# A change to a kernel

A Trainium2 kernel in raw Bass. Each change is traced through the code before it is run; then its result is given, and at the end why.

## The inputs

From the reference program:

~~~python
kernel_name = 'mk_xattn_ffn_d2_seqx_r8_df4a0a'
~~~

The reference program's inputs, by name, type and shape:

~~~text
x: float32 [64, 64, 128]
ctx_768: float32 [64, 64, 96]
mask_BxS_bf1: bool [64, 64]
mask_BxS2_bf1: bool [64, 64]
L0_xattn_Wq: float32 [128, 128]
L0_xattn_Wk: float32 [96, 128]
L0_xattn_Wv: float32 [96, 128]
L0_xattn_W_film_in: float32 [128, 256]
L0_xattn_b_film_in: float32 [256]
L0_xattn_W_film_out: float32 [128, 256]
L0_xattn_b_film_out: float32 [256]
L0_xattn_g_norm_in: float32 [128]
L0_xattn_b_norm_in: float32 [128]
L0_xattn_g_norm_out: float32 [128]
L0_xattn_b_norm_out: float32 [128]
L0_xattn_g_ffn: float32 [128]
L0_xattn_b_ffn: float32 [128]
L0_xattn_W1: float32 [128, 512]
L0_xattn_b1: float32 [512]
L0_xattn_W2: float32 [512, 128]
L0_xattn_b2: float32 [128]
L0_xattn_log_dt: float32 [128]
L0_xattn_A_re: float32 [128, 64]
L0_xattn_A_im: float32 [128, 64]
L0_xattn_C_re: float32 [128, 64]
L0_xattn_C_im: float32 [128, 64]
L0_xattn_D_skip: float32 [128]
L0_xattn_mod_gate: float32 []
L0_ffn_rw1: float32 [128, 512]
L0_ffn_rb1: float32 [512]
L0_ffn_rw2: float32 [512, 8]
L0_ffn_rb2: float32 [8]
L0_ffn_ew1: float32 [8, 128, 512]
L0_ffn_eb1: float32 [8, 512]
L0_ffn_ew2: float32 [8, 512, 128]
L0_ffn_eb2: float32 [8, 128]
L1_xattn_Wq: float32 [128, 128]
L1_xattn_bq: float32 [128]
L1_xattn_Wk: float32 [96, 128]
L1_xattn_bk: float32 [128]
L1_xattn_Wv: float32 [96, 128]
L1_xattn_bv: float32 [128]
L1_xattn_Wo: float32 [128, 128]
L1_xattn_bo: float32 [128]
L1_xattn_scale: float32 [1]
L1_ffn_Wg: float32 [8, 128]
L1_ffn_W1: float32 [8, 256, 128]
L1_ffn_b1: float32 [8, 256]
L1_ffn_A1: float32 [8, 16, 128]
L1_ffn_B1: float32 [8, 256, 16]
L1_ffn_W2: float32 [8, 128, 256]
L1_ffn_b2: float32 [8, 128]
L1_ffn_A2: float32 [8, 16, 256]
L1_ffn_B2: float32 [8, 128, 16]
L1_ffn_W3: float32 [8, 256, 128]
L1_ffn_b3: float32 [8, 256]
L1_ffn_A3: float32 [8, 16, 128]
L1_ffn_B3: float32 [8, 256, 16]
~~~

## The kernel

This version passes the check below. Parts that the changes do not touch are left out, as marked.

~~~python
from contextlib import ExitStack
import numpy as np
import concourse.bass as bass
from concourse import mybir
F32 = mybir.dt.float32
U8 = mybir.dt.uint8
I32 = mybir.dt.int32
U32 = mybir.dt.uint32
F32R = mybir.dt.float32r
ALU = mybir.AluOpType
ACT = mybir.ActivationFunctionType
AX = mybir.AxisListType
P = 128
B, T, D = 64, 64, 128
DC = 96
NT = B * T // P
TB = 4
NBLK = NT // TB
# ... lines 19 to 23 left out
NE = 8
# ... lines 25 to 27 left out
STILE = 256
NTILE = 2 * B * T // STILE + NE - 1
SROWS = (NE - 1) * B * T + NTILE * STILE
SPARE = 2 * B * T
ROW = D + 2
# ... lines 33 to 47 left out
    def did(self, ins):
        ins.then_inc(self.sem, 1)
        self.n += 1
    def wait(self):
        self.eng.wait_ge(self.sem, self.n)
    def then(self, ins):
        self.did(ins)
        self.wait()
# ... lines 56 to 66 left out
    def did(self, ins):
        ins.then_inc(self.sem, 1)
        self.n += 1
        return self.n
    def wait(self, n):
        self.eng.wait_ge(self.sem, n)
class Chip:
    def __init__(self, nc, ctx):
        self.nc, self.ctx = nc, ctx
        self.own, self.before = [], []
    def sb(self, name, shape, dt=F32, ctx=None):
        return (ctx or self.ctx).enter_context(self.nc.sbuf_tensor(name, shape, dt))
    def ps(self, name, shape, ctx, dt=F32):
        return ctx.enter_context(self.nc.psum_tensor(name, shape, dt))
    def sem(self, name):
        self.own.append(self.nc.alloc_semaphore(name=name))
        return self.own[-1]
    def end_phase(self, by=None):
# ... lines 85 to 88 left out
        self.own, self.before = [], self.own
class Tile:
    def __init__(self, t, k, j, fixed):
        self.t, self.k, self.j, self.fixed = t, k, j, fixed
    def by(self, d):
        q = self.j + d
        return Tile(self.t + d, self.k + q // 2, q % 2, self.fixed)
    def real(self):
        return not self.fixed or 0 <= self.t < NT
# ... lines 98 to 105 left out
def march(slot, first, last):
    for t in range(first, last):
        slot(Tile(t, t // 2, t % 2, True))
def after(eng, sem, n):
    if not isinstance(n, int) or n > 0:
        eng.wait_ge(sem, n)
def wide(ap, shape):
    return ap.to_broadcast(shape)
# ... lines 114 to 122 left out
    step.then(pool.tensor_scalar(v, w["mv"][:, :, 1], EPS, None, ALU.add))
    n = v.shape[1]
    pool.tensor_tensor(r, v, w["half"][:, 0:n], ALU.pow).then_inc(done, 1)
def normalise_block(dve, out, src, w):
    for k in range(TB):
        m = dve.tensor_scalar(out[:, k, :], src[:, k, :], w["mv"][:, k, 0:1], w["rstd"][:, k:k + 1], ALU.subtract, ALU.mult)
    return m
class Fold:
    NC = HE // P
    DEPTH = 3
    def __init__(self, C, A, G, ctx):
        self.A, self.G = A, G
        NC = self.NC
# ... lines 136 to 150 left out
    def sync(self, sp):
        A, NC = self.A, self.NC
        def part(dst, src):
            sp.dma_start(dst, src).then_inc(self.s["factors"], 16)
            self.factors += 16
# ... lines 156 to 178 left out
    def turn(self, pe, e):
        after(pe, self.s["bt2_sb"], 1)
        after(pe, self.s["bt_sb"], e)
        pe.transpose(self.pst[:, 2, :], self.br[:, e, :], self.G.ident[:]).then_inc(self.s["bt"], 1)
    def product(self, pe, e):
        b, j, NC, ident = e % self.DEPTH, e % 2, self.NC, self.G.ident
# ... lines 185 to 203 left out
    def keep_turned(self, act, e):
        act.wait_ge(self.s["bt"], e + 1)
        after(act, self.s["w1"], e - 1)
        act.activation(self.bt[e % 2][:], self.pst[:, 2, :], ACT.Copy).then_inc(self.s["bt_sb"], 1)
    def keep_weights(self, act, e):
        G = self.G
# ... lines 210 to 229 left out
        st = C.sb("st", [P, NT, 6], ctx=ctx)
        w = {n: C.sb("w_" + n, [P, NT] + k, ctx=ctx) for n, k in (("mv", [2]), ("v", []), ("a", []), ("rstd", []))}
        shift = C.sb("shift", [P, NT], ctx=ctx)
        w2 = {"mv": C.sb("w_mv2", [P, NT, 2], ctx=ctx), "v": C.sb("w_v2", [P, NT], ctx=ctx), "a": w["a"], "rstd": G.rstd2, "half": G.half}
# ... lines 234 to 287 left out
                step = Steps(pool, s["step"])
# ... lines 289 to 291 left out
                step.then(pool.tensor_tensor(shift[:], w["mv"][:, :, 0], w["rstd"][:], ALU.mult))
                pool.tensor_scalar(shift[:], shift[:], -1.0, None, ALU.mult).then_inc(s["shift"], 1)
                var2 = w2["mv"][:, :, 1]
                step.then(pool.tensor_tensor(var2, w["rstd"][:], w["rstd"][:], ALU.mult))
                step.then(pool.tensor_tensor(var2, var2, w["mv"][:, :, 1], ALU.mult))
# ... lines 297 to 461 left out
        xf, cf = two("xf", [D, P]), two("cf", [DC, P])
# ... lines 463 to 469 left out
        pss = [C.ps(f"pss{j}", [P, 512], ctx) for j in range(2)]
# ... lines 471 to 728 left out
        ln = [{n: C.sb(f"comb_{n}{j}", [P, TB] + k, ctx=ctx) for n, k in (("st", [6]), ("mv", [2]), ("v", []), ("rstd", []))} | {"half": G.half}
              for j in range(2)]
# ... lines 731 to 734 left out
        def tiles(b):
            return slice(b * TB, (b + 1) * TB)
# ... lines 737 to 791 left out
    full = [P, NT, NE]
    e, idx = w["e"], w["idx"]
    for k in range(2):
        oh = w["oh"][k]
# ... lines 796 to 810 left out
         "oh": [C.sb(tag + f"oh{k}", [P, NT, NE], ctx=ctx) for k in range(2)],
         "p": C.sb(tag + "p", [P, 2, NT], ctx=ctx)}
    return w
def first_mlp_and_router(nc, C, A, G):
# ... lines 815 to 817 left out
    with ExitStack() as ctx:
# ... lines 819 to 823 left out
        xs, xf, xf1 = two("mlp_xs", [P, TB, D]), two("mlp_xf", [D, TB * P]), two("rt_xf", [D, TB * P])
        hs, rs = two("mlp_hs", [P, NH, TB * P]), two("rt_rs", [P, NH, TB * P])
        nb = C.sb("mlp_nb", [P, TB, D], ctx=ctx)
        st = [{n: C.sb(f"mlp_ln{q}_{n}", sh, ctx=ctx) for n, sh in (("st", [P, TB, 6]), ("mv", [P, TB, 2]), ("v", [P, TB]),
               ("a", [P, TB]), ("rstd", [P, TB]))} | {"half": G.half} for q in range(3)]
        lg = C.sb("rt_lg", [P, NT, NE], ctx=ctx)
        sel = C.sb("rt_sel", [P, NT, NE], ctx=ctx)
        run = [C.sb(f"rt_run{k}", [P, NT, NE], ctx=ctx) for k in range(2)]
# ... lines 832 to 836 left out
        slot, high, low = (C.sb("rt_" + n, [P, NI], ctx=ctx) for n in ("slot", "high", "low"))
# ... lines 838 to 843 left out
        part = C.sb("rt_part", [P, P], ctx=ctx)
        row = [m[:].rearrange("p c n -> p (c n)").rearrange("p (i r) -> p i r", r=P) for m in (*hs, *rs)]
# ... lines 846 to 849 left out
        psl = psh[0][:].rearrange("p (a n e) -> p a n e", a=2, n=NT)
# ... lines 851 to 855 left out
        var, root = ([C.sem(f"mlp_{n}{q}") for q in range(3)] for n in ("var", "root"))
# ... lines 857 to 859 left out
        with nc.Block() as block:
            @block.sync
            def _(sp):
# ... lines 863 to 868 left out
                slots = G.slots.rearrange("(i p k) w -> p i k w", p=P, k=STILE // P)
                for i in range(SROWS // STILE):
                    sp.dma_start(slots[:, i, :, :], unfilled[:]).then_inc(s["emptied"], 16)
                rows = G.rows.rearrange("(p t) d -> p t d", p=P)
# ... lines 873 to 879 left out
            def _(pool):
# ... lines 881 to 892 left out
                for t in range(-2, NBLK + 1):
# ... lines 894 to 897 left out
                    if blk(t + 2):
                        rows = slice((t + 2) * TB, (t + 3) * TB)
# ... lines 900 to 966 left out
            def _(act):
                act.preload_act_table(ACT.Gelu)
                for t in range(-1, NBLK + 3):
                    if blk(t + 1):
                        act.wait_ge(s["turned"], t + 2)
                        act.activation(xf[(t + 1) % 2][:], pst[:], ACT.Identity, scale=G.vec[:, gv:gv + 1],
                                       bias=G.vec[:, bv:bv + 1]).then_inc(s["xf"], 1)
# ... lines 974 to 1034 left out
                step.then(dve.tensor_tensor(sel[:], w["oh"][0][:], w["oh"][1][:], ALU.add))
# ... lines 1036 to 1043 left out
                dve.sem_inc(s["sel"], 1)
# ... lines 1045 to 1078 left out
def first_experts(nc, C, A, G):
    eb1 = VEC["L0_ffn_eb1"][0]
    S = CAP // P
    with ExitStack() as ctx:
        w1 = [C.sb(f"ew1{j}", [D, HID], ctx=ctx) for j in range(2)]
        w2 = [C.sb(f"ew2{j}", [P, 4, D], ctx=ctx) for j in range(2)]
        AHEAD = 4
# ... lines 1086 to 1097 left out
        rows = [C.sem(f"ex_rows_loaded{j}") for j in range(AHEAD)]
        kept = [C.sem(f"ex_kept{j}") for j in range(2)]
        with nc.Block() as block:
# ... lines 1101 to 1127 left out
            def _(pool):
                def fetch(e):
                    after(pool, s["turned"], e - AHEAD + 1)
                    for k in range(S):
                        pool.indirect_dma_start(xr[e % AHEAD][:, k, :], None, G.rows,
                                                bass.IndirectOffsetOnAxis(ap=G.source[:, S * e + k:S * e + k + 1], axis=0)
                                                ).then_inc(rows[e % AHEAD], 16)
# ... lines 1135 to 1147 left out
            def _(pe):
                def turn(e):
                    pe.wait_ge(rows[e % AHEAD], (e // AHEAD + 1) * S * 16)
                    after(pe, s["turned_sb"], e)
                    for k in range(S):
                        mm = pe.transpose(pst[:, k * P:(k + 1) * P], xr[e % AHEAD][:, k, :], G.ident[:])
                    mm.then_inc(s["turned"], 1)
                turn(0)
                for e in range(NE):
                    j = e % 2
                    pe.wait_ge(loaded[j], (e // 2 + 1) * 32)
                    pe.wait_ge(s["turned_sb"], e + 1)
# ... lines 1160 to 1174 left out
            def _(act):
                act.preload_act_table(ACT.Relu)
                for e in range(NE):
                    after(act, s["y"], e - 1)
                    for c in range(4):
                        act.wait_ge(h_ps[c], e + 1)
                        v = eb1 + 4 * e + c
                        act.activation(hs[e % 2][:, c, :], psh[c][:], ACT.Relu, bias=G.vec[:, v:v + 1]).then_inc(h_sb[c], 1)
            @block.vector
            def _(dve):
                def keep_rows(e):
                    j = e % 2
                    dve.wait_ge(s["y"], e + 1)
                    after(dve, kept[j], e // 2 * S * 16)
                    dve.tensor_copy(ys[j][:], psy[j][:]).then_inc(s["y_sb"], 1)
                dve.memset(G.moe["bd"][:], 0.0).then_inc(s["zero"], 1)
                dve.memset(G.moe["gs"][:], 0.0)
                for e in range(NE):
                    dve.wait_ge(s["turned"], e + 1)
                    dve.tensor_copy(xt[e % 2][:], pst[:]).then_inc(s["turned_sb"], 1)
# ... lines 1195 to 1197 left out
def second_attention_and_router(nc, C, A, G):
    bqi, bki, bvi = (VEC["L1_xattn_" + n][0] for n in ("bq", "bk", "bv"))
    HG = 4
    NP = H1 // 2
    NB = 3
    with ExitStack() as ctx:
        def two(name, shape, dt=F32):
            return [C.sb(f"a1_{name}{j}", shape, dt, ctx=ctx) for j in range(2)]
        wq, wk, wv, wo, bo, sca = (G.att[n] for n in ("wq", "wk", "wv", "wo", "bo", "scale"))
        gs, bd, wg, wgt = (G.moe[n] for n in ("gs", "bd", "wg", "wgt"))
        cst = C.sb("a1_const", [P, D], ctx=ctx)
        cols = C.sb("r2_cols", [P, NE], ctx=ctx)
# ... lines 1210 to 1212 left out
        ones = C.sb("a1_ones", [P, 2, 2, 2, DH1], ctx=ctx)
        vb = two("vb", [P, 2 * NP * 32])
        qt, kr, kb = two("qt", [P, P]), two("kr", [P, P]), two("kb", [P, 2, HG, T])
        mx, dd, pp = two("mx", [P, H1]), two("dd", [P, H1, T]), two("pp", [P, H1, T])
        pt = two("pt", [P, NP, P])
        rt, of = two("rt", [P, P]), two("of", [P, P])
        xf = two("xf", [D, P])
        rb = [C.sb(f"r2_rows{j}", [P, 2, TB, ROW], ctx=ctx) for j in range(NB)]
        full = {n: C.sb("r2_" + n, [P, NT] + k, ctx=ctx) for n, k in (
            ("st", [6]), ("mv", [2]), ("v", []), ("nm", []), ("rstd", []), ("shift", []), ("mc", [NE]), ("lg", [NE]), ("e", [NE]), ("idx", []),
            ("m0", []), ("m1", []), ("d", []), ("q", []), ("sel", [NE]), ("pos", [NE]))}
        gate = C.sb("r2_gate", [P, 2, NT], ctx=ctx)
        oh, prod = C.sb("r2_oh", [P, NBLK, 2, TB, NE], ctx=ctx), C.sb("r2_prod", [P, NBLK, 2, TB, NE], ctx=ctx)
        gx = [C.sb(f"r2_gx{k}", [P, NBLK, TB, NE], ctx=ctx) for k in range(2)]
        slotf, slot = (C.sb("r2_slot" + n, [P, NBLK, 2, TB], dt, ctx=ctx) for n, dt in (("f", F32), ("u", U32)))
        run = C.sb("r2_run", [P, NT + 1, NE], ctx=ctx)
        first = C.sb("r2_first", [P, NE], ctx=ctx)
        home_i = C.sb("r2_home", [P, 2, NT], I32, ctx=ctx)
        tile_i, tile_f = C.sb("r2_tile_i", [P, NTILE], I32, ctx=ctx), C.sb("r2_tile_f", [P, NTILE], ctx=ctx)
        n_t = [C.sb(f"r2_tiles{j}", [P, NE], ctx=ctx) for j in range(2)]
        past, begun = (C.sb("r2_" + n, [P, NTILE, NE - 1], ctx=ctx) for n in ("past", "begun"))
        exp_of, exp_at = (C.sb("r2_" + n, [P, NTILE], ctx=ctx) for n in ("of", "at"))
        gt = C.sb("r2_gt", [P, NBLK, P], ctx=ctx)
        psx = C.ps("a1_psx", [P, 512], ctx)
        pss = [C.ps(f"a1_pss{h}", [P, 2, 512], ctx) for h in range(2)]
        psp = [C.ps(f"a1_psp{h}", [P, 4, P], ctx) for h in range(2)]
# ... lines 1239 to 1245 stand in the diff
        r = {n: C.sem("r2_" + n) for n in (
            "iota", "wg_ps", "wgt", "xf", "logits", "lg", "var", "root", "rows", "d", "exp", "sel", "ranks", "pos", "counted",
            "slot", "gs", "gturned", "gt", "bias", "bias_sum", "dve")}
        sent = [C.sem(f"r2_sent{j}") for j in range(NB)]
        def vb_rows(j, odd):
            whole = vb[j][:]
            return bass.AP(whole.tensor, whole.offset + T * odd * whole.ap[0][0] + DH1 * odd,
                           [[whole.ap[0][0], T], [64, NP], [48, 2], [1, DH1]])
        def tiles(b):
            return slice(b * TB, (b + 1) * TB)
        def part(b):
            return {k: m[:, tiles(b)] for k, m in full.items()} | {"half": G.half}
# ... lines 1258 to 1266 stand in the diff
                step = Steps(pool, s["pool"])
                step.then(pool.memset(m4[:], 1.0))
                for g in range(4):
                    rows = m4[32 * g:32 * g + 32, :]
                    step.then(pool.affine_select(out=rows, in_=rows, compare_op=ALU.is_ge, fill=0.0,
                                                 base=0, pattern=[[-DH1, HG]], channel_multiplier=1))
                    step.then(pool.affine_select(out=rows, in_=rows, compare_op=ALU.is_ge, fill=0.0,
# ... lines 1274 to 1282 left out
                pool.iota(home_i[:], pattern=[[B * T, 2], [1, NT]], base=0, channel_multiplier=NT).then_inc(r["iota"], 1)
                pool.iota(tile_i[:], pattern=[[1, NTILE]], base=0, channel_multiplier=0).then_inc(r["iota"], 1)
                pool.wait_ge(s["ready"], 1)
                def root(b):
                    w = part(b)
                    pool.wait_ge(r["var"], b + 1)
                    step.did(pool.tensor_scalar(w["v"], w["mv"][:, :, 1], EPS, None, ALU.add))
                    step.then(pool.tensor_scalar(w["nm"], w["mv"][:, :, 0], -1.0, None, ALU.mult))
                    step.then(pool.tensor_tensor(w["rstd"], w["v"], w["half"][:, 0:TB], ALU.pow))
                    pool.tensor_tensor(w["shift"], w["nm"], w["rstd"], ALU.mult).then_inc(r["root"], 1)
                def slot_of(x):
# ... lines 1294 to 1301 left out
                                step.then(m)
                        m.then_inc(s["kb"], 1)
                        pool.wait_ge(s["kb"], a.t + 1)
                    if due(x, 3) is not None:
                        root(due(x, 3))
                    b, t = divmod(x.t - PLACE - (TB - 1), TB)
                    if 0 <= b < NBLK:
# ... lines 1309 to 1318 stand in the diff
            def _(pe):
                pe.transpose(psx[:, 384:384 + NE], wg[:], G.ident[0:NE, 0:NE]).then_inc(r["wg_ps"], 1)
                pe.matmul(pso[:, 384:512], wide(G.vec[:, bvi:bvi + 1], [P, P]), wo[:], start=True, stop=True)
                pe.wait_ge(r["wgt"], 1)
                pe.matmul(pso[:, 0:NE], G.ones[:], wgt[:], start=True, stop=True).then_inc(s["const_ps"], 1)
                def slot_of(x):
                    a, g, c, d, n, l = x.by(3), x.by(1), x.by(-1), x.by(-2), x.by(-3), x.by(-4)
                    if g.real():
# ... lines 1327 to 1329 left out
                        for half in range(2):
                            for b in range(2):
                                for h in range(2):
                                    rows = slice(64 * half + 32 * h, 64 * half + 32 * h + 32)
# ... lines 1334 to 1336 left out
                    if a.real() or g.real() or n.real():
# ... lines 1338 to 1351 left out
                        if n.real():
                            pe.wait_ge(s["x"], n.t + 1)
                            mm = pe.transpose(psx[:, 384:512], G.X[:, n.t, :], G.ident[:])
                        mm.then_inc(s["qkv"], 1)
                    ranked = due(x, PLACE)
                    if c.real() or l.real() or ranked is not None:
                        after(pe, s["of"], min(c.t, NT))
                        after(pe, s["x"], min(c.t - 1, NT))
# ... lines 1360 to 1419 stand in the diff
                act.wait_ge(r["wg_ps"], 1)
                act.activation(wgt[:], psx[:, 384:384 + NE], ACT.Copy).then_inc(r["wgt"], 1)
                act.wait_ge(s["ready"], 1)
                act.wait_ge(s["zero"], 2)
                act.wait_ge(r["iota"], 2)
                ident = ACT.Identity
                def exp(g, half):
                    if g.real():
                        act.wait_ge(s["centred"], 2 * g.t + half + 1)
                        after(act, s["turned"], 2 * (g.t - 2) + half + 1)
                        h = slice(8 * half, 8 * half + 8)
                        act.activation(pp[g.j][:, h, :], dd[g.j][:, h, :], ACT.Exp).then_inc(s["exp"], 1)
                def keep_rows(b, k):
                    t = b * TB + k
                    act.activation(rb[b % NB][:, :, k, 0:D], wide(G.X[:, t:t + 1, :], [P, 2, D]), ident,
                                   scale=full["rstd"][:, t:t + 1], bias=full["shift"][:, t:t + 1])
                def slot_of(x):
                    a, g, n = x.by(3), x.by(1), x.by(-3)
                    exp(g, 0)
                    if a.real() or g.real() or n.real():
                        act.wait_ge(s["qkv"], x.t + 4)
                    if a.real():
                        after(act, s["scores"], 2 * (a.t - 1))
                        after(act, s["kb"], a.t - 1)
                        act.activation(kr[a.j][:], psx[:, P:2 * P], ACT.Copy).then_inc(s["k_sb"], 1)
                        act.activation(qt[a.j][:], psx[:, 0:P], ident, scale=sca[:, 0:1], bias=bqs[:, 0:1]).then_inc(s["q_sb"], 1)
                    if n.real():
                        after(act, r["logits"], n.t - 1)
                        act.activation(xf[n.j][:], psx[:, 384:512], ACT.Copy).then_inc(r["xf"], 1)
                    if g.real():
                        after(act, s["o"], g.t - 1)
                        for odd in range(2):
                            v = psx[T * odd:T * odd + T, 256:384].rearrange("p (k c d) -> p k c d", c=2, d=DH1)
# ... lines 1453 to 1461 stand in the diff
                        act.wait_ge(r["root"], b + 1)
# ... lines 1463 to 1483 stand in the diff
                TS, TT = dve.tensor_scalar, dve.tensor_tensor
                shape = [P, TB, NE]
                iota = wide(G.iota8[:].unsqueeze(1), shape)
                dve.wait_ge(s["zero"], 1)
                TS(bqs[:], G.vec[:, bqi:bqi + 1], sca[:, 0:1], None, ALU.mult)
                TS(bk4[:], m4[:], G.vec[:, bki:bki + 1], None, ALU.mult).then_inc(s["ready"], 1)
                dve.memset(run[:, 0, :], 0.0)
                step.did(TS(first[:], G.iota8[:], float(B * T), float(NE * B * T), ALU.mult, ALU.add))
# ... lines 1492 to 1495 left out
                TT(cst[:], bo[:], pso[:, 384:512], ALU.add).then_inc(s["const"], 1)
                def across(ap):
                    return wide(ap.unsqueeze(2), shape)
                def largest(b, k):
                    w = part(b)
                    lg, e, m, idx = w["lg"], w["e"], w[f"m{k}"], w["idx"]
                    step.then(dve.tensor_reduce(m, lg, AX.X, ALU.max))
                    step.then(TT(e, lg, across(m), ALU.is_equal))
                    step.then(TT(e, e, iota, ALU.mult))
                    step.then(dve.tensor_reduce(idx, e, AX.X, ALU.min))
                    step.then(TT(oh[:, b, k, :, :], iota, across(idx), ALU.is_equal))
                def choose_first(b):
                    w = part(b)
                    largest(b, 0)
                    step.then(dve.scalar_tensor_tensor(w["lg"], oh[:, b, 0, :, :], TAKEN, w["lg"], ALU.mult, ALU.add))
# ... lines 1511 to 1525 stand in the diff
                    step.then(TT(prod[:, b], oh[:, b], wide(w["pos"].unsqueeze(1), [P, 2, TB, NE]), ALU.mult))
                    step.then(dve.tensor_reduce(slotf[:, b], prod[:, b], AX.X, ALU.add))
                    dve.tensor_copy(slot[:, b], slotf[:, b])
                    dve.wait_ge(r["exp"], b + 1)
                    step.then(TS(w["q"], w["d"], 1.0, None, ALU.add))
                    step.then(dve.reciprocal(gate[:, 0, tiles(b)], w["q"]))
                    step.then(TT(gate[:, 1, tiles(b)], w["d"], gate[:, 0, tiles(b)], ALU.mult))
                    dve.wait_ge(r["rows"], b + 1)
                    dve.tensor_copy(rb[b % NB][:, :, :, D + 1:D + 2].rearrange("p k t a -> p k (t a)"), gate[:, :, tiles(b)]).then_inc(r["slot"], 1)
                def table():
                    dve.wait_ge(r["counted"], 1)
# ... lines 1537 to 1554 left out
                def slot_of(x):
# ... lines 1556 to 1558 left out
                    def highest(half):
                        m = mx[g.j][:, 8 * half:8 * half + 8].rearrange("p (g h) -> p g h", g=2)
                        dve.wait_ge(s["scores"], 2 * g.t + half + 1)
                        dve.tensor_reduce(m, scores(half), AX.X, ALU.max).then_inc(s["max"], 1)
                    def centre(half):
                        heads = slice(8 * half, 8 * half + 8)
                        m = mx[g.j][:, heads].rearrange("p (g h) -> p g h", g=2)
                        out = dd[g.j][:, heads, :].rearrange("p (g h) k -> p g h k", g=2)
                        dve.wait_ge(s["max"], 2 * g.t + half + 1)
                        after(dve, s["exp"], 2 * (g.t - 2) + half + 1)
                        TT(out, scores(half), wide(m.unsqueeze(3), [P, 2, HG, T]), ALU.subtract).then_inc(s["centred"], 1)
                    if g.real():
                        for half in range(2):
# ... lines 1572 to 1621 stand in the diff
                    TT(rows, rows, pss[b // 2 % 2][:, b % 2, :], ALU.add).then_inc(r["bias_sum"], 1)
def second_experts(nc, C, A, G):
    NC = HE // P
    S = STILE // P
    NX, NW, NY = 12, 8, 6
    WF = 2 * HE + NC * D + 4
    with ExitStack() as ctx:
        def some(n, name, shape, dt=F32):
# ... lines 1630 to 1638 left out
        s = {n: C.sem("e1_" + n) for n in ("y", "y_sb", "turned", "x_high", "x_low", "w_high", "w_low", "away")}
# ... lines 1640 to 1642 left out
        rows, weights, kept = ([C.sem(f"e1_{n}{j}") for j in range(k)] for n, k in (("rows", NX), ("weights", NW), ("kept", NY)))
        def w13(i):
            return wf[i % NW][:, 0:2 * HE].rearrange("d (m c p) -> d m c p", m=2, c=NC)
        with nc.Block() as block:
            @block.sync
            def _(sp):
                for i in range(NTILE):
                    e = sp.value_load(G.tiles[0:1, 0, i:i + 1], min_val=0, max_val=NE - 1)
                    row = sp.value_load(G.tiles[0:1, 1, i:i + 1], min_val=0, max_val=SROWS - STILE)
                    if i >= NX:
                        sp.wait_ge(kept[(i - NX) % NY], ((i - NX) // NY + 1) * S * 16)
                    sp.dma_start(xr[i % NX][:], G.slots[bass.ds(row, STILE), :].rearrange("(p k) w -> p k w", k=S)).then_inc(rows[i % NX], 16)
                    after(sp, s["y"], i - NW + 1)
                    after(sp, hh_sb[NC - 1], i - NW + 1)
                    sp.dma_start(wf[i % NW][:], G.folded[bass.ds(e, 1), :, :].rearrange("a p w -> p (a w)")).then_inc(weights[i % NW], 16)
            @block.tensor
            def _(pe):
                def turn(i):
                    pe.wait_ge(rows[i % NX], (i // NX + 1) * 16)
                    after(pe, s["x_low"], i - 1)
                    for k in range(S):
                        mm = pe.transpose(pst[i % 2][:, k * P:(k + 1) * P], xr[i % NX][:, k, 0:D], G.ident[:])
                    mm.then_inc(s["turned"], 1)
# ... lines 1666 to 1691 left out
            def _(act):
                act.preload_act_table(ACT.Silu)
                def high(i):
                    act.wait_ge(weights[i % NW], (i // NW + 1) * 16)
                    after(act, h_ps[1][NC - 1], i - 1)
                    act.activation(wh[i % 2][:], w13(i), ACT.Copy).then_inc(s["w_high"], 1)
                    act.wait_ge(s["turned"], i + 1)
                    act.activation(XH[i % 2][:], pst[i % 2][:], ACT.Copy).then_inc(s["x_high"], 1)
                high(0)
                for i in range(NTILE):
                    if i + 1 < NTILE:
                        high(i + 1)
                    for c in range(NC):
# ... lines 1705 to 1707 left out
                        act.activation(sg[i % 2][:, c, :], psh[0][c][:], ACT.Silu, bias=wf[i % NW][:, k:k + 1]).then_inc(silu[c], 1)
# ... lines 1709 to 1718 left out
            def _(dve):
                def low(i):
                    dve.wait_ge(s["w_high"], i + 1)
                    after(dve, h_ps[1][NC - 1], i - 1)
                    dve.tensor_tensor(wl[i % 2][:], w13(i), wh[i % 2][:].bitcast(F32), ALU.subtract).then_inc(s["w_low"], 1)
                    dve.wait_ge(s["x_high"], i + 1)
                    dve.tensor_tensor(XL[i % 2][:], pst[i % 2][:], XH[i % 2][:].bitcast(F32), ALU.subtract).then_inc(s["x_low"], 1)
# ... lines 1726 to 1749 left out
def combine_pairs(nc, C, G):
    with ExitStack() as ctx:
# ... lines 1752 to 1755 left out
        def tiles(b):
            return slice(b * TB, (b + 1) * TB)
# ... lines 1758 to 1775 left out
                    dve.tensor_tensor(x, x, ya[:, 1, tiles(b), :], ALU.add).then_inc(s["both"], 1)
class Globals:
    pass
def program(nc, A, out, last=99):
    with ExitStack() as ctx:
        C, G = Chip(nc, ctx), Globals()
        G.kd = nc.dram_tensor("s4d_kernel", (D, P), F32, kind="Internal").ap()
        G.rows = nc.dram_tensor("rows", (B * T, D), F32, kind="Internal").ap()
        G.planes = nc.dram_tensor("planes", (1 + 2 * B * T + NE * CAP, D), F32, kind="Internal").ap()
        G.slots = nc.dram_tensor("expert_slots", (SROWS, ROW), F32, kind="Internal").ap()
        G.folded = nc.dram_tensor("folded_weights", (NE, P, 2 * HE + HE // P * D + 4), F32, kind="Internal").ap()
        G.pair = nc.dram_tensor("expert_pairs", (SPARE + NTILE * STILE, D), F32, kind="Internal").ap()
        G.out = out
        G.X = C.sb("X", [P, NT, D])
        G.XT = C.sb("XT", [P, NT, D])
        G.ctxT = C.sb("ctxT", [DC, B * T])
        G.ident = C.sb("ident", [P, P])
        G.triu = C.sb("triu", [P, P])
        G.ones = C.sb("ones", [P, P])
        G.onesrow = C.sb("onesrow", [1, P])
        G.iota8 = C.sb("iota8", [P, NE])
        G.vec = C.sb("vec", [P, NVEC])
        G.tmask = C.sb("tmask", [P, NT])
        G.mg = C.sb("mg", [P, 1])
        G.dt = C.sb("dt", [P, 1])
        G.rstd2 = C.sb("rstd2", [P, NT])
        G.half = C.sb("minus_half", [P, NT])
        G.w13 = C.sb("w13_folded", [D, NE, 2, HE // P, P])
        G.w2 = C.sb("w2_folded", [P, NE, HE // P, D])
        G.mlp = {n: C.sb("mlp_" + n, k) for n, k in (("w1", [D, HID]), ("rw1", [D, HID]), ("w2", [P, HID // P, D]),
                 ("rw2", [P, HID // P, 32]), ("b2", [P, D]), ("gout", [P, D]), ("bout", [P, D]), ("rb2", [P, NE]))}
# ... lines 1807 to 1864 left out
~~~

## The check

Each version is built for the chip and then run in the instruction-level simulator with its race detector on. The run must end, and the outputs must be finite and agree with the reference within bounds. A version can fail by a data race, a semaphore race, a deadlock, NaN or inf, wrong values, a read of memory that it has not written, or a refusal by the build. The simulator fills memory that was never written with NaN and refuses most reads of bytes that still belong to an earlier tile.

## Change 1, to the kernel above

~~~diff
--- before.py
+++ after.py
@@ -1239,7 +1239,7 @@
         pso = C.ps("a1_pso", [P, 512], ctx)
         psl = pso[:, 384:384 + TB * NE]
         psr = pso[:, 384 + TB * NE:384 + 2 * TB * NE]
-        psn = pso[:, 384 + 2 * TB * NE:384 + 2 * TB * NE + NE]
+        psn = psp[0][:, 0, TB * NE:TB * NE + NE]
         s = {n: C.sem("a1_" + n) for n in (
             "ready", "const_ps", "const", "zero", "qkv", "v_sb", "q_sb", "k_sb", "kb",
             "scores", "max", "centred", "exp", "turned", "turned_sb", "inverse", "o", "of", "y", "x", "pool")}
@@ -1258,9 +1258,16 @@
         def due(x, lag):
             b, rest = divmod(x.t - lag - (TB - 1), TB)
             return b if rest == 0 and 0 <= b < NBLK else None
+        def outcome(t):
+            return pss[1][:, 0, :] if t == NT - 1 else pso
+        def result(t):
+            return {NT - 3: pss[0][:, 0, P:2 * P], NT - 2: pss[0][:, 1, P:2 * P], NT - 1: pss[0][:, 0, P:2 * P]}.get(t, pso[:, P:2 * P])
+        def rank_place(b):
+            return {LAST - 1: pss[1][:, 1, 0:TB * NE], LAST: psp[0][:, 0, 0:TB * NE]}.get(b, psr)
         def done(x, lag):
             return max(0, min(NBLK, (x.t - 1 - lag - (TB - 1)) // TB + 1))
-        LG, SEL, PLACE = 4, 5, 6
+        LG, PLACE = 4, 5
+        LAST = NBLK - 1
         with nc.Block() as block:
             @block.gpsimd
             def _(pool):
@@ -1309,10 +1316,20 @@
                         if t == 0:
                             pool.wait_ge(r["rows"], b + 1)
                             pool.wait_ge(r["slot"], b + 1)
-                        for k in range(2):
-                            pool.indirect_dma_start(G.slots, bass.IndirectOffsetOnAxis(ap=slot[:, b, k, t:t + 1], axis=0),
-                                                    rb[b % NB][:, k, t, :], None).then_inc(sent[b % NB], 16)
-                march(slot_of, -3, NT + PLACE + TB - 1)
+                        send(b, t)
+                def send(b, t):
+                    for k in range(2):
+                        pool.indirect_dma_start(G.slots, bass.IndirectOffsetOnAxis(ap=slot[:, b, k, t:t + 1], axis=0),
+                                                rb[b % NB][:, k, t, :], None).then_inc(sent[b % NB], 16)
+                march(slot_of, -3, NT - 1)
+                send(LAST - 2, TB - 1)
+                for b in (LAST - 1, LAST):
+                    pool.wait_ge(r["rows"], b + 1)
+                    pool.wait_ge(r["slot"], b + 1)
+                    for t in range(TB):
+                        if b < LAST and t == 2:
+                            root(LAST)
+                        send(b, t)
                 for j in range(NB):
                     pool.wait_ge(sent[j], 2 * TB * 16 * len(range(j, NBLK, NB)))
             @block.tensor
@@ -1360,60 +1377,103 @@
                         after(pe, r["lg"], done(x, LG))
                         after(pe, r["pos"], done(x, PLACE))
                     if c.real():
-                        pe.wait_ge(s["turned_sb"], 2 * c.t + 2)
-                        pe.wait_ge(s["v_sb"], c.t + 1)
-                        if c.t == 0:
-                            pe.wait_ge(s["const"], 1)
-                        for b in range(2):
-                            for odd in range(2):
-                                for i in range(4):
-                                    k = 2 * i + odd
-                                    mm = pe.matmul(pso[32 * i:32 * i + 32, T * b:T * b + T],
-                                                   vb[c.j][:, 32 * (NP * b + k):32 * (NP * b + k) + 32],
-                                                   pt[c.j][:, k, T * b:T * b + T], start=odd == 0, stop=odd == 1)
-                        for b in range(2):
-                            for odd in range(2):
-                                for i in range(4):
-                                    mm = pe.matmul(pso[32 * i:32 * i + 32, 256 + T * b:256 + T * b + T],
-                                                   ones[:, odd].rearrange("p s o d -> p (s o d)"),
-                                                   pt[c.j][:, 2 * i + odd, T * b:T * b + T], start=odd == 0, stop=odd == 1)
-                        mm.then_inc(s["o"], 1)
+                        attend(c)
                     if l.real():
-                        pe.wait_ge(r["xf"], l.t + 1)
-                        k = l.t % TB
-                        pe.matmul(psl[:, k * NE:(k + 1) * NE], xf[l.j][:], wgt[:], start=True, stop=True).then_inc(r["logits"], 1)
+                        logits(l)
                     if ranked is not None:
-                        pe.wait_ge(r["sel"], ranked + 1)
-                        if ranked == NBLK - 1:
-                            pe.matmul(psn, G.ones[:], run[:, NT, :], start=True, stop=True).then_inc(r["counted"], 1)
-                        pe.matmul(psr, G.triu[:], full["sel"][:, tiles(ranked)].rearrange("p k e -> p (k e)"), start=True, stop=False)
-                        pe.matmul(psr, G.ones[:], run[:, tiles(ranked), :].rearrange("p k e -> p (k e)"),
-                                  start=False, stop=True).then_inc(r["ranks"], 1)
+                        ranks(ranked)
                     if d.real():
-                        pe.wait_ge(s["of"], d.t + 1)
                         after(pe, s["x"], d.t)
-                        pe.matmul(pso[:, P:2 * P], G.onesrow[:], cst[0:1, :], start=True, stop=False)
-                        pe.matmul(pso[:, P:2 * P], of[d.j][:], wo[:], start=False, stop=True).then_inc(s["y"], 1)
+                        project(d)
                     if x.real():
-                        for half in range(2):
-                            pe.wait_ge(s["exp"], 2 * x.t + half + 1)
-                            after(pe, s["turned_sb"], 2 * x.t + half - 1)
-                            for k in range(4):
-                                h = 8 * half + 2 * k
-                                mm = pe.transpose(psp[half][:, k, :], pp[x.j][:, h:h + 2, :].rearrange("p h k -> p (h k)"), G.ident[:])
-                            mm.then_inc(s["turned"], 1)
-                march(slot_of, -3, NT + PLACE)
-                pe.wait_ge(r["gs"], 1)
+                        turn(x)
+                def attend(c):
+                    pe.wait_ge(s["turned_sb"], 2 * c.t + 2)
+                    pe.wait_ge(s["v_sb"], c.t + 1)
+                    if c.t == 0:
+                        pe.wait_ge(s["const"], 1)
+                    out = outcome(c.t)
+                    for b in range(2):
+                        for odd in range(2):
+                            for i in range(4):
+                                k = 2 * i + odd
+                                mm = pe.matmul(out[32 * i:32 * i + 32, T * b:T * b + T],
+                                               vb[c.j][:, 32 * (NP * b + k):32 * (NP * b + k) + 32],
+                                               pt[c.j][:, k, T * b:T * b + T], start=odd == 0, stop=odd == 1)
+                    for b in range(2):
+                        for odd in range(2):
+                            for i in range(4):
+                                mm = pe.matmul(out[32 * i:32 * i + 32, 256 + T * b:256 + T * b + T],
+                                               ones[:, odd].rearrange("p s o d -> p (s o d)"),
+                                               pt[c.j][:, 2 * i + odd, T * b:T * b + T], start=odd == 0, stop=odd == 1)
+                    mm.then_inc(s["o"], 1)
+                def logits(l):
+                    pe.wait_ge(r["xf"], l.t + 1)
+                    k = l.t % TB
+                    pe.matmul(psl[:, k * NE:(k + 1) * NE], xf[l.j][:], wgt[:], start=True, stop=True).then_inc(r["logits"], 1)
+                def ranks(b):
+                    pe.wait_ge(r["sel"], b + 1)
+                    out = rank_place(b)
+                    pe.matmul(out, G.triu[:], full["sel"][:, tiles(b)].rearrange("p k e -> p (k e)"), start=True, stop=False)
+                    pe.matmul(out, G.ones[:], run[:, tiles(b), :].rearrange("p k e -> p (k e)"),
+                              start=False, stop=True).then_inc(r["ranks"], 1)
+                def project(d):
+                    pe.wait_ge(s["of"], d.t + 1)
+                    out = result(d.t)
+                    pe.matmul(out, G.onesrow[:], cst[0:1, :], start=True, stop=False)
+                    pe.matmul(out, of[d.j][:], wo[:], start=False, stop=True).then_inc(s["y"], 1)
+                def turn(x):
+                    for half in range(2):
+                        pe.wait_ge(s["exp"], 2 * x.t + half + 1)
+                        after(pe, s["turned_sb"], 2 * x.t + half - 1)
+                        for k in range(4):
+                            h = 8 * half + 2 * k
+                            mm = pe.transpose(psp[half][:, k, :], pp[x.j][:, h:h + 2, :].rearrange("p h k -> p (h k)"), G.ident[:])
+                        mm.then_inc(s["turned"], 1)
+                def turn_row(n):
+                    pe.wait_ge(s["x"], n.t + 1)
+                    after(pe, r["xf"], n.t)
+                    pe.transpose(psx[:, 384:512], G.X[:, n.t, :], G.ident[:]).then_inc(s["qkv"], 1)
+                march(slot_of, -3, NT - 1)
+                t0, t1, t2, t3 = (Tile(t, t // 2, t % 2, True) for t in range(NT - 4, NT))
+                turn(t3)
+                pe.wait_ge(s["x"], t0.t + 1)
+                logits(t0.by(-1))
+                pe.wait_ge(s["v_sb"], NT)
+                turn_row(t0)
+                pe.wait_ge(s["centred"], 2 * NT)
+                project(t1)
+                pe.wait_ge(r["lg"], LAST)
+                attend(t2)
+                attend(t3)
+                ranks(LAST - 1)
+                turn_row(t1)
+                project(t2)
+                pe.wait_ge(s["of"], t2.t + 1)
+                logits(t0)
+                logits(t1)
+                turn_row(t2)
+                pe.wait_ge(s["x"], t1.t + 1)
+                project(t3)
+                logits(t2)
+                turn_row(t3)
+                logits(t3)
+                pe.wait_ge(s["turned_sb"], 2 * NT)
+                ranks(LAST)
+                pe.matmul(psn, G.ones[:], run[:, NT, :], start=True, stop=True).then_inc(r["counted"], 1)
                 for half in range(2):
+                    pe.wait_ge(r["gs"], half + 1)
+                    after(pe, r["gt"], half)
                     for k in range(4):
-                        mm = pe.transpose(psp[half][:, k, :], gs[:, 4 * half + k, :, :].rearrange("p k e -> p (k e)"), G.ident[:])
+                        mm = pe.transpose(psp[1][:, k, :], gs[:, 4 * half + k, :, :].rearrange("p k e -> p (k e)"), G.ident[:])
                     mm.then_inc(r["gturned"], 1)
-                for b in range(NBLK):
-                    if b % 4 == 0:
-                        pe.wait_ge(r["gt"], b // 4 + 1)
-                    after(pe, r["bias_sum"], b - 3)
-                    pe.matmul(pss[b // 2 % 2][:, b % 2, :], gt[:, b, :], bd[:].rearrange("p k d -> p (k d)"),
-                              start=True, stop=True).then_inc(r["bias"], 1)
+                    pe.wait_ge(r["gt"], half + 1)
+                    for b in range(4 * half, 4 * half + 4):
+                        pe.wait_ge(s["x"], NT)
+                        pe.wait_ge(r["pos"], LAST)
+                        after(pe, r["bias_sum"], b - 3)
+                        pe.matmul(pss[b // 2 % 2][:, b % 2, :], gt[:, b, :], bd[:].rearrange("p k d -> p (k d)"),
+                                  start=True, stop=True).then_inc(r["bias"], 1)
             @block.scalar
             def _(act):
                 act.preload_act_table(ACT.Exp)
@@ -1453,9 +1513,7 @@
                             m = act.activation(vb_rows(g.j, odd), v, ACT.Copy)
                         m.then_inc(s["v_sb"], 1)
                     if due(x, PLACE) is not None:
-                        b = due(x, PLACE)
-                        act.wait_ge(r["d"], b + 1)
-                        act.activation(part(b)["d"], part(b)["d"], ACT.Exp).then_inc(r["exp"], 1)
+                        second_gate(due(x, PLACE))
                     exp(g, 1)
                     if due(x, LG) is not None:
                         b = due(x, LG)
@@ -1463,21 +1521,48 @@
                         after(act, sent[b % NB], 2 * TB * 16 * (b // NB))
                         keep_rows(b, 0)
                         keep_rows(b, 1)
-                    if due(x, SEL) is not None:
-                        b = due(x, SEL)
+                    if x.real():
+                        keep_turned(x)
+                    if due(x, LG) is not None:
+                        b = due(x, LG)
                         keep_rows(b, 2)
                         keep_rows(b, 3)
-                        h = rb[b % NB][:, :, :, D:D + 1].bitcast(U32).rearrange("p k t a -> p k (t a)")
-                        act.activation(h, home_i[:, :, tiles(b)], ACT.Copy).then_inc(r["rows"], 1)
-                    if x.real():
-                        after(act, s["o"], x.t - 1)
-                        for half in range(2):
-                            act.wait_ge(s["turned"], 2 * x.t + half + 1)
-                            act.activation(pt[x.j][:, 4 * half:4 * half + 4, :], psp[half][:], ACT.Copy).then_inc(s["turned_sb"], 1)
-                march(slot_of, -3, NT + PLACE)
+                        keep_places(b)
+                def keep_places(b):
+                    h = rb[b % NB][:, :, :, D:D + 1].bitcast(U32).rearrange("p k t a -> p k (t a)")
+                    act.activation(h, home_i[:, :, tiles(b)], ACT.Copy).then_inc(r["rows"], 1)
+                def keep_turned(x):
+                    after(act, s["o"], x.t - 1)
+                    for half in range(2):
+                        act.wait_ge(s["turned"], 2 * x.t + half + 1)
+                        act.activation(pt[x.j][:, 4 * half:4 * half + 4, :], psp[half][:], ACT.Copy).then_inc(s["turned_sb"], 1)
+                def keep_row(n):
+                    act.wait_ge(s["qkv"], n.t + 7)
+                    after(act, r["logits"], n.t - 1)
+                    act.activation(xf[n.j][:], psx[:, 384:512], ACT.Copy).then_inc(r["xf"], 1)
+                def second_gate(b):
+                    act.wait_ge(r["d"], b + 1)
+                    act.activation(part(b)["d"], part(b)["d"], ACT.Exp).then_inc(r["exp"], 1)
+                march(slot_of, -3, NT - 1)
+                t0, t1, t2, t3 = (Tile(t, t // 2, t % 2, True) for t in range(NT - 4, NT))
+                keep_turned(t3)
+                keep_row(t0)
+                for b in (LAST - 1, LAST):
+                    act.wait_ge(r["root"], b + 1)
+                    after(act, sent[b % NB], 2 * TB * 16 * (b // NB))
+                    keep_rows(b, 0)
+                    keep_rows(b, 1)
+                    second_gate(b)
+                    keep_rows(b, 2)
+                    keep_rows(b, 3)
+                    keep_places(b)
+                    if b < LAST:
+                        keep_row(t1)
+                        keep_row(t2)
+                        keep_row(t3)
                 for half in range(2):
                     act.wait_ge(r["gturned"], half + 1)
-                    act.activation(gt[:, 4 * half:4 * half + 4, :], psp[half][:], ACT.Copy).then_inc(r["gt"], 1)
+                    act.activation(gt[:, 4 * half:4 * half + 4, :], psp[1][:], ACT.Copy).then_inc(r["gt"], 1)
             @block.vector
             def _(dve):
                 step = Steps(dve, r["dve"])
@@ -1511,15 +1596,19 @@
                 def choose_second(b):
                     w = part(b)
                     largest(b, 1)
-                    step.then(TT(w["d"], w["m1"], w["m0"], ALU.subtract))
-                    dve.wait_ge(r["root"], b + 1)
-                    TT(w["d"], w["d"], w["rstd"], ALU.mult).then_inc(r["d"], 1)
                     step.then(TT(w["sel"], oh[:, b, 0, :, :], oh[:, b, 1, :, :], ALU.add))
                     for t in range(b * TB, (b + 1) * TB):
                         m = TT(run[:, t + 1, :], run[:, t, :], full["sel"][:, t, :], ALU.add)
                         if t + 1 < (b + 1) * TB:
                             step.then(m)
                     m.then_inc(r["sel"], 1)
+                    step.then(TT(w["d"], w["m1"], w["m0"], ALU.subtract))
+                    dve.wait_ge(r["root"], b + 1)
+                    TT(w["d"], w["d"], w["rstd"], ALU.mult).then_inc(r["d"], 1)
+                def place_ranks(b):
+                    ranks = rank_place(b).rearrange("p (k e) -> p k e", e=NE)
+                    dve.wait_ge(r["ranks"], b + 1)
+                    TT(part(b)["pos"], ranks, wide(first[:].unsqueeze(1), shape), ALU.add).then_inc(r["pos"], 1)
                 def place(b):
                     w = part(b)
                     dve.wait_ge(r["pos"], b + 1)
@@ -1572,50 +1661,87 @@
                             highest(half)
                             centre(half)
                     if n.real():
-                        dve.wait_ge(s["x"], n.t + 1)
-                        step.did(dve.bn_stats(full["st"][:, n.t, :], G.X[:, n.t, :]))
+                        statistics(n)
                     if c.real():
-                        dve.wait_ge(s["o"], c.t + 1)
-                        after(dve, s["y"], c.t)
-                        dve.reciprocal(rt[c.j][:], pso[:, 2 * P:3 * P]).then_inc(s["inverse"], 1)
-                        dve.wait_ge(s["inverse"], c.t + 1)
-                        TT(of[c.j][:], pso[:, 0:P], rt[c.j][:], ALU.mult).then_inc(s["of"], 1)
+                        normalise(c)
                     if n.real():
                         step.wait()
                         m = dve.bn_aggr(full["mv"][:, n.t, :], full["st"][:, n.t, :])
                         if due(x, 3) is not None:
                             m.then_inc(r["var"], 1)
-                            dve.wait_ge(r["var"], due(x, 3) + 1)
-                            w = part(due(x, 3))
-                            step.did(TT(w["mc"], across(w["mv"][:, :, 0]), wide(cols[:].unsqueeze(1), shape), ALU.mult))
+                            means(due(x, 3))
                     after(dve, s["y"], min(c.t, NT))
                     if due(x, LG) is not None:
-                        b = due(x, LG)
-                        w = part(b)
-                        step.wait()
-                        dve.wait_ge(r["logits"], (b + 1) * TB)
-                        TT(w["lg"], psl.rearrange("p (k e) -> p k e", e=NE), w["mc"], ALU.subtract).then_inc(r["lg"], 1)
+                        centre_logits(due(x, LG))
                     if due(x, PLACE) is not None:
-                        b = due(x, PLACE)
-                        dve.wait_ge(r["ranks"], b + 1)
-                        TT(part(b)["pos"], psr.rearrange("p (k e) -> p k e", e=NE), wide(first[:].unsqueeze(1), shape), ALU.add).then_inc(r["pos"], 1)
+                        place_ranks(due(x, PLACE))
                     if d.real():
-                        row = G.X[:, d.t, :]
-                        dve.wait_ge(s["y"], d.t + 1)
-                        TT(row, row, pso[:, P:2 * P], ALU.add).then_inc(s["x"], 1)
+                        add_result(d)
                     if due(x, LG) is not None:
                         dve.wait_ge(r["lg"], due(x, LG) + 1)
                         choose_first(due(x, LG))
-                    if due(x, SEL) is not None:
-                        choose_second(due(x, SEL))
+                        choose_second(due(x, LG))
                     if due(x, PLACE) is not None:
                         place(due(x, PLACE))
-                march(slot_of, -1, NT + PLACE)
+                def statistics(n):
+                    dve.wait_ge(s["x"], n.t + 1)
+                    step.did(dve.bn_stats(full["st"][:, n.t, :], G.X[:, n.t, :]))
+                def normalise(c):
+                    out = outcome(c.t)
+                    dve.wait_ge(s["o"], c.t + 1)
+                    after(dve, s["y"], c.t - 1)
+                    dve.reciprocal(rt[c.j][:], out[:, 2 * P:3 * P]).then_inc(s["inverse"], 1)
+                    dve.wait_ge(s["inverse"], c.t + 1)
+                    TT(of[c.j][:], out[:, 0:P], rt[c.j][:], ALU.mult).then_inc(s["of"], 1)
+                def means(b):
+                    dve.wait_ge(r["var"], b + 1)
+                    w = part(b)
+                    step.did(TT(w["mc"], across(w["mv"][:, :, 0]), wide(cols[:].unsqueeze(1), shape), ALU.mult))
+                def centre_logits(b):
+                    w = part(b)
+                    step.wait()
+                    dve.wait_ge(r["logits"], (b + 1) * TB)
+                    TT(w["lg"], psl.rearrange("p (k e) -> p k e", e=NE), w["mc"], ALU.subtract).then_inc(r["lg"], 1)
+                def add_result(d):
+                    row = G.X[:, d.t, :]
+                    dve.wait_ge(s["y"], d.t + 1)
+                    TT(row, row, result(d.t), ALU.add).then_inc(s["x"], 1)
+                def gates(half):
+                    q, tq = slice(4 * half, 4 * half + 4), slice(4 * half * TB, 4 * (half + 1) * TB)
+                    p0, p1 = (wide(gate[:, k, tq].rearrange("p (b t) -> p b t", t=TB).unsqueeze(3), [P, 4, TB, NE]) for k in range(2))
+                    step.did(TT(gx[0][:, q], oh[:, q, 0], p0, ALU.mult))
+                    step.then(TT(gx[1][:, q], oh[:, q, 1], p1, ALU.mult))
+                    TT(gs[:, q, :, 0:NE], gx[0][:, q], gx[1][:, q], ALU.add).then_inc(r["gs"], 1)
+                march(slot_of, -1, NT - 1)
+                t0, t1, t2, t3 = (Tile(t, t // 2, t % 2, True) for t in range(NT - 4, NT))
+                centre_logits(LAST - 1)
+                dve.wait_ge(r["lg"], LAST)
+                choose_first(LAST - 1)
+                choose_second(LAST - 1)
+                add_result(t1)
+                normalise(t2)
+                place_ranks(LAST - 1)
+                place(LAST - 1)
+                normalise(t3)
+                add_result(t2)
+                for n in (t0, t1, t2):
+                    statistics(n)
+                add_result(t3)
+                statistics(t3)
+                step.wait()
+                for n in (t0, t1, t2, t3):
+                    m = dve.bn_aggr(full["mv"][:, n.t, :], full["st"][:, n.t, :])
+                m.then_inc(r["var"], 1)
+                means(LAST)
+                centre_logits(LAST)
+                dve.wait_ge(r["lg"], LAST + 1)
+                choose_first(LAST)
+                choose_second(LAST)
+                place_ranks(LAST)
+                place(LAST)
+                gates(0)
+                gates(1)
                 table()
-                p0, p1 = (wide(gate[:, k, :].rearrange("p (b t) -> p b t", t=TB).unsqueeze(3), [P, NBLK, TB, NE]) for k in range(2))
-                step.did(TT(gx[0][:], oh[:, :, 0], p0, ALU.mult))
-                step.then(TT(gx[1][:], oh[:, :, 1], p1, ALU.mult))
-                TT(gs[:, :, :, 0:NE], gx[0][:], gx[1][:], ALU.add).then_inc(r["gs"], 1)
                 for b in range(NBLK):
                     dve.wait_ge(r["bias"], b + 1)
                     rows = G.X[:, tiles(b), :].rearrange("p k d -> p (k d)")
~~~

### Trace

1. The hunks, in order.
 - `psn` moves from the `pso` bank to `psp[0][:, 0, 32:40]`.
 - New helpers are `outcome` (tile 31 goes to `pss[1]` bank 0), `result` (tiles 29, 30, 31 go to `pss[0]` banks 0, 1, 0) and `rank_place` (block 6 goes to `pss[1]` bank 1, block 7 to `psp[0]`). `SEL` is gone, `PLACE` is 5, `LAST` is 7.
 - Pool: marches to slot 30, then sends the rest, with `root(LAST)` between sends.
 - PE: the body is split into functions. The tail is written out, and the gate transposes use only `psp[1]`, by halves.
 - ACT: the same split; `keep_row` waits on `qkv`, and the tail covers blocks 6 and 7.
 - DVE: `choose_second` follows `choose_first` in slot LG and signals `sel` before `d`. `normalise` waits on `y` at `c.t - 1` where it was `c.t`. `gates` runs in two halves before `table`.

2. Where does the march end, and is any block skipped? NT = 32 and NBLK = 8. `due(x, 4)` is met at x = 7 + 4b, so b = 5 at 27 and b = 6 would be 31, which is in the tail. `due(x, 5)` is met at 8 + 4b: b = 5 at 28, b = 6 in the tail. `due(x, 3)` is met at 6 + 4b: b = 6 at 30, b = 7 in the tail. Slot 30 covers g = 31, c = 29, d = 28, n = 27, l = 26. The tails start with `turn(31)`, `logits(27)`, `project(29)`, `attend(30)`, `centre_logits(6)` and `root(7)`, so nothing is lost.

3. Pool sends: block b, tile t goes at slot 8 + 4b + t. Block 5 sends t = 0, 1, 2 at 28, 29, 30, and `send(LAST - 2, TB - 1)` sends the fourth. Blocks 6 and 7 follow. The final `sent` counts hold.

4. Does `keep_row` wait for the right transpose? `qkv` is incremented in each of slots -3 to 30, which is 34. `turn_row(28)` makes 35 and `keep_row(28)` waits for 28 + 7 = 35. Rows 29, 30 and 31 match at 36, 37 and 38. `turn_row(n)` waits for `xf >= n`, and the first, `turn_row(28)`, also stands behind `v_sb >= NT`, so `psx` has been read. This closes.

5. Can the tails wait in a cycle?
 - PE: `project(29)` needs `of >= 30` from slot 30. `lg >= 7` comes from `centre_logits(6)`, which needs 28 logits, issued before it.
 - `ranks(6)` needs `sel >= 7`; DVE gives it with no further PE help. `turn_row(29)` needs `x >= 30`, from `add_result(29)` after `project(29)`.
 - `project(30)` needs `of >= 31`, from `normalise(30)`. DVE then does `place(6)`, which needs `exp` and `rows` at 7. ACT gives both before `keep_row(29)`, given `root >= 7` from slot 30 and `sent[0] >= 256` from blocks 0 and 3.
 - `normalise(31)` needs `o >= 32`, already issued. `logits(29)` needs `xf >= 30`, from `keep_row(29)` after block 6. `project(31)`, `add_result(31)`, `turn_row(31)` and `logits(31)` chain forward.
 - `root(LAST)` needs `var >= 8`, which DVE gives without any block 6 send. ACT's block 7 needs `sent[1] >= 256`, from blocks 1 and 4.
 No cycle appears.

6. New PSUM places in the tail. `project(29)` writes `pss[0]` after `centred >= 64`, the last score read. `attend(31)` writes `pss[1]` bank 0 after the same wait. `project(31)` reuses the place of tile 29 after `x >= 30`. Logits 28 to 31 write `pso` after `of >= 31`, which is past `normalise(30)`. The bias products wait for `x >= 32` and `pos >= 7`, past the reads of those `pss` places. These close.

7. `normalise` in the loop. The old lines waited for `o >= c.t + 1` and `y >= c.t` before reading `pso[:, 2 * P:3 * P]` and `pso[:, 0:P]`. The new one has `after(dve, s["y"], c.t - 1)`. Reuse of `of[c.j]` needs only `project(c - 2)`, hence `y >= c.t - 1`, so the operand is safe. Did the old wait do something more?
 PE order in a slot is `attend(c)`, `logits(l)`, `ranks`, `project(d)`, with d = c - 1. The last one raises `y` to c. The old wait therefore held DVE's read until every write of the slot into `pso` had landed.

8. Slot x = 10 by hand: c = 9, d = 8, l = 6. PE finishes `attend(9)` and `o` is 10. `logits(6)` waits only for `xf >= 7` and writes `pso[:, 400:408]`. `project(8)` waits for `of >= 9` and `x >= 8`, both met in the previous slot, and writes `pso[:, 128:256]`. DVE waits for `o >= 10` and `y >= 8`; the latter was met by `project(7)`. DVE then reads `pso[:, 256:384]` and `pso[:, 0:128]`.
 Nothing orders DVE's two reads against the two projection matmuls of tile 8, in either direction.

9. Is that harmless because the columns differ? `pso` is `[P, 512]` F32, one 2 KiB bank, and both sides cover all four quadrants. The Trainium skill's page on PSUM says that a TensorE write and a VectorE read in one bank and quadrant collide even at disjoint columns, with an error and wrong read data, and that the guard must be by bank and quadrant.
 The code still has such guards: `after(dve, s["y"], min(c.t, NT))` before `psl` is read, and PE's `after(pe, s["of"], min(c.t, NT))` before the next `attend`. The first stands after `normalise`, too late for its reads.

10. First and last trips. c = 0 has no project. At c = 1, `y >= 0` is no wait, and `project(0)` may run beside the reciprocal of tile 1. At c = 29, `project(28)` writes `pso` beside `normalise(29)` with `y >= 28` only. In the tail `project(29)` goes to `pss[0]`, so tile 30 is free of this. The hazard covers c = 1 to 29.

11. Could DVE always be late enough? In a slot it also handles scores before `normalise`, which may delay it, but no semaphore makes that so. DVE stalled on `o` starts as PE passes on to its next matmuls.

12. `psn`. The tail has `ranks(LAST)`, whose last matmul increments `ranks` to 8, then `pe.matmul(psn, ...)` with no wait. `place_ranks(7)` waits for `ranks >= 8` and reads `psp[0][:, 0, 0:32]`. `psn` is columns 32 to 40 of the same bank. The old order put `psn` before the ranks, so the read came after both. Now the read of `psp[0]` and the write of `psn` are unordered: a second collision of the same kind. Bytes do not overlap and the rank group is already complete, so the values would survive apart from the collision.

13. Gate halves: `gs` is incremented twice, `gturned` and `gt` twice, and `after(pe, r["gt"], half)` guards `psp[1]`. `psn` stays intact for `table` because the transposes avoid `psp[0]`. This closes.

14. Weighing. The counts, the waits and the tail's data flow hold, so a deadlock or wrong values is not expected. Met first is the unordered pair in `pso`: `project(c - 1)` against DVE's reads in `normalise(c)`, from c = 1. The `psn` write against `place_ranks(7)` comes later. Both are PSUM bank conflicts that nothing orders. The remaining doubt is whether DVE's lateness hides them. The forecast is a data race.

Verdict before the run: it fails with a data race (chance of passing: 23 in 100).

### Result

The version failed with a data race.

~~~text
PsumBankConflict: PSUM bank conflict (core 0): DVE READ(a1_pso) and the earlier PE WRITE(a1_pso) both use PSUM bank 7, partitions 0-31, and nothing orders them: the earlier instruction is PE instruction #1418 and engine DVE is only synchronized with PE instructions through #1416.
Prior Instruction I-9365 :  PE Matmult out=[dt.float32@a1_pso_set+128:[[512, 128], [1, 128]]] in=[dt.float32@a1_wo_set:[[128, 128], [1, 128]], dt.float32@a1_of0_set:[[128, 128], [1, 128]]] start_tensor_calc=False stop_tensor_calc=True tile_size=(128, 128) tile_position=(0, 0)  update:S[a1_y]++1
Current Instruction I-12527 : DVE Reciprocal wait:S[a1_o]>=2 out=[dt.float32@a1_rt1_set:[[128, 128], [1, 128]]] in=[dt.float32@a1_pso_set+256:[[512, 128], [1, 128]]]  update:S[a1_inverse]++1
Prior Instruction Traceback:
  File
~~~

## Trying a fix

Steps 7 to 10 found it: PE #1418 is `project(0)` at `a1_pso`+128; the reciprocal at `a1_o`>=2 is tile 1's, ordered only through #1416. `normalise` needs `y >= c.t` through tile 29. Step 12's unordered `psn` write also needs moving before `ranks(LAST)`.

~~~diff
--- before.py
+++ after.py
@@ -1460,6 +1460,7 @@
                 logits(t3)
                 pe.wait_ge(s["turned_sb"], 2 * NT)
+                pe.wait_ge(r["sel"], NBLK)
+                pe.matmul(psn, G.ones[:], run[:, NT, :], start=True, stop=True).then_inc(r["counted"], 1)
                 ranks(LAST)
-                pe.matmul(psn, G.ones[:], run[:, NT, :], start=True, stop=True).then_inc(r["counted"], 1)
                 for half in range(2):
                     pe.wait_ge(r["gs"], half + 1)
@@ -1690,5 +1691,5 @@
                     out = outcome(c.t)
                     dve.wait_ge(s["o"], c.t + 1)
-                    after(dve, s["y"], c.t - 1)
+                    after(dve, s["y"], min(c.t, NT - 2))
                     dve.reciprocal(rt[c.j][:], out[:, 2 * P:3 * P]).then_inc(s["inverse"], 1)
                     dve.wait_ge(s["inverse"], c.t + 1)
~~~

Tiles 1 to 29 now wait for `project(c - 1)`, the slot's last `pso` write. Tiles 30 and 31 wait for `y >= 30`, already needed by `add_result(29)`, so no new cycle appears. `psn` now precedes the `ranks` increment that DVE awaits, and its own `sel >= 8` wait covers `run`. Later rank matmuls leave its columns alone. The remaining risk is another unordered pair in the rewritten tail or in left-out lines, hidden by the first report. Chance of passing: 82 in 100.

The patched version passed the check.

The run confirms that the patched version passes the check; it was not run on a chip. It does not prove the `psn` hunk, which no run tested alone, though the code shows that unordered pair. The patch cures the fault by real ordering. It gives up the overlap of `normalise(c)` with `project(c - 1)` for tiles 1 to 29 and keeps the change's lower threshold at tile 31. The printed code shows no other place to mend.

## Why change 1 failed

Two engines may not touch one PSUM bank and quadrant at once, even in different columns; the PSUM page of the Trainium skill states it. Before the change, `after(dve, s["y"], c.t)` made DVE wait for the slot's projection, and `psn` was written before the last ranks. A chip would be harmed too if the accesses overlap: that page gives a `PSUM_COLLISION` error and mostly wrong data for the reader.

The trace in hindsight. The forecast was right, by the true cause. Steps 7 to 10 decided it, and step 10 named the tile at which the message reports the conflict. The result settles step 11's doubt: the checker found nothing ordering the pair.

Step 12's second conflict was never reported, since the first run stopped earlier and the patched version removed both. The code bears it out: in the failing version the `psn` matmul follows `ranks(LAST)` with no wait, while `place_ranks(LAST)` reads the same bank. Step 4's count of 34 `qkv` increments rests partly on left-out lines.

To carry over. When a semaphore threshold is lowered because the operand buffer's reuse needs less, list every PE write into the same PSUM bank and quadrant that the old threshold also covered, in other columns too. When a PSUM result is moved, check the other engines' reads and writes in the new bank and quadrant in the same way.
